# A change to a kernel

A Trainium2 kernel in raw Bass. Each change is traced through the code before it is run; then its result is given, and at the end why.

## The inputs

The reference program's inputs, by name, type and shape:

~~~text
L0_attn_x: float32 [8, 512, 128]
L0_attn_Wq: float32 [128, 128]
L0_attn_bq: float32 [128]
L0_attn_Wk: float32 [128, 128]
L0_attn_bk: float32 [128]
L0_attn_Wv: float32 [128, 128]
L0_attn_bv: float32 [128]
L0_attn_Wo: float32 [128, 128]
L0_attn_bo: float32 [128]
L0_ffn_W1: float32 [512, 128]
L0_ffn_b1: float32 [512]
L0_ffn_W2: float32 [128, 512]
L0_ffn_b2: float32 [128]
~~~

## The kernel

This version passes the check below. Parts that the changes do not touch are left out, as marked.

~~~python
from contextlib import ExitStack
import numpy as np
import concourse.bass as bass
from concourse import mybir
ALU = mybir.AluOpType
ACT = mybir.ActivationFunctionType
AX_X = mybir.AxisListType.X
F32 = mybir.dt.float32
F32R = mybir.dt.float32r
F16 = mybir.dt.float16
BF16 = mybir.dt.bfloat16
P = 128
B, S, D = 8, 512, 128
H = 16
DH = D // H
F = 512
T = S // P
FT = F // P
QUAD = 4
NQ = H // QUAD
NPAIR = H // 2
PARTS = 2
PROD = PARTS * PARTS * DH
ROWS_MAX = PROD + 1
ROWS_EXP = ROWS_MAX + PARTS
STEPS = NPAIR * T
QSTEPS = 2 * T
ALL_STEPS = B * STEPS
ALL_QUADS = B * NQ
LEAD = 12
PV_LAG = 3
RING = 4
UNITS = 3
WIN = 48
ODD = 16
LN_EPS = 1e-5
Q_EPS = 1e-5
SCALE = float(DH) ** -0.5
STACK_LANDED = 16 * 4
ROPE_STEPS = 5
SPLIT_STEPS = 2
CONST_DMAS = 10
AHEAD = {"ffn1": 2, "values": 1, "post": -1, "core": 0}
SIDE = {
# ... lines 45 to 54 left out
FIRST_SIDE = {0: ("attn_T", 0, 1, 0), 1: ("k", 0, 1, 0), 2: ("q", 0, 1, 0), 3: ("ffn1_T", 0, 2, 0),
              4: ("ffn1_up", 0, 2, 0), 6: ("ffn1_up", 1, 2, 0), 7: ("ffn1_up", 2, 2, 0), 8: ("ffn1_up", 3, 2, 0)}
STATS = {4: ("ffn1", 3), 9: ("ffn2", -1), 13: ("attn", 2)}
def on(kind, b):
    return {"ffn1": b + 2 < B, "values": b + 1 < B, "post": b > 0, "core": b < B}[kind]
def side_of(b, n):
    if b == 0 and n in FIRST_SIDE:
        return FIRST_SIDE[n]
    name, arg, kind = SIDE.get(n, (None, None, None))
    if name is None or not on(kind, b):
        return None
    if name == "max_T":
        quad = b * NQ + arg
        return (name, 0, quad, 0) if quad < ALL_QUADS else None
    return (name, arg, b + AHEAD[kind], 0)
def heads_copied_at(b, n):
    if n == 2 and b > 0:
        return b * 2 - 1
    if n == 18 and b < B:
        return b * 2
    return None
def ffn_uses(n, j, banks):
    return ([(f"{n}_T", 0, j, banks[0])] + [(f"{n}_up", f, j, banks[(1 + f) % 3]) for f in range(FT)]
            + [(f"{n}_down", t, j, banks[(1 + FT) % 3]) for t in range(T)])
PROLOGUE = (ffn_uses("ffn1", 0, (0, 1, 2)) + [("attn_T", 0, 0, 0), ("k", 0, 0, 1), ("q", 0, 0, 2), ("v", 0, 0, 0)]
            + ffn_uses("ffn1", 1, (1, 2, 0)))
EPILOGUE = ([("heads_T", 1, B - 1, 0), ("out_T", 0, B - 1, 1), ("out", 0, B - 1, 2)]
            + ffn_uses("ffn2", B - 1, (0, 1, 2)))
FILL = {("ffn1_T", 0, 0): 4, ("ffn1_up", 0, 0): 8, ("attn_T", 0, 0): 20, ("k", 0, 0): 6, ("v", 0, 0): 6,
        ("ffn1_up", 0, 1): 6, ("ffn1_down", 0, 1): 4}
FILL_FIRST = 20
FILL_BEFORE_MAX = 24
FILL_BETWEEN_MAX = 2
FILL_BEFORE_EXP = 16
TAIL_FILL = {("out_T", 0): 6, ("out", 0): 6, ("ffn2_T", 0): 30, ("ffn2_up", 0): 10, ("ffn2_down", 0): 6}
def max_use(k):
    return k if k < LEAD else LEAD + 2 * (k - LEAD) + 1
def exp_use(n):
    return LEAD + (2 * n if n < ALL_STEPS - LEAD else n + ALL_STEPS - LEAD)
def user_of(use):
    if use < LEAD:
        return "max", use
    n, half = divmod(use - LEAD, 2)
    if n < ALL_STEPS - LEAD:
        return ("max", n + LEAD) if half else ("exp", n)
    return "exp", use - LEAD - (ALL_STEPS - LEAD)
def wait(engine, semaphore, value):
    if value > 0:
        engine.wait_ge(semaphore, value)
def macaron_layer(nc, x, wq, bq, wk, bk, wv, bv, wo, bo, w1, b1, w2, b2, ident, rope_cos, rope_sin, out):
    with ExitStack() as ctx:
        def sb(name, shape, dt=F32):
            return ctx.enter_context(nc.sbuf_tensor(name, shape, dt))
        def psum(name, shape, dt=F32):
            return ctx.enter_context(nc.psum_tensor(name, shape, dt))
        def sem(name):
            return ctx.enter_context(nc.semaphore(name))
        resid = sb("resid", [P, B * T, D])
# ... lines 113 to 116 left out
        hidden = sb("hidden", [P, FT, S])
        w1_raw = sb("w1_raw", [P, F])
        w2_raw = sb("w2_raw", [P, FT, D])
        w1_q = sb("w1_q", [P, F], F16)
        w2_q = sb("w2_q", [P, FT, D])
        w_proj = sb("w_proj", [P, 4, D])
        b1_col = sb("b1_col", [P, FT])
        bqk_col = sb("bqk_col", [P, 2])
        rows = sb("rows", [P, 3, D])
        b2_half = sb("b2_half", [P, 1, D])
        bv_rows = sb("bv_rows", [P, T, D])
        ident_f = sb("ident_f", [P, P])
        ones_f = sb("ones_f", [P, P])
# ... lines 130 to 133 left out
        minus_half = sb("minus_half", [P, T])
        normed = {n: sb(f"normed_{n}", [P, T, D]) for n in ("ffn1", "attn", "ffn2")}
        stats = {n: sb(f"stats_{n}", [P, T, 6]) for n in normed}
        mean_var = {n: sb(f"mean_var_{n}", [P, T, 2]) for n in normed}
        var_eps = {n: sb(f"var_eps_{n}", [P, T]) for n in normed}
        rstd = {n: sb(f"rstd_{n}", [P, T]) for n in normed}
        xb = {n: sb(f"xb_{n}", [P, T, D]) for n in ("ffn1", "out", "ffn2")}
        is_low, is_high = (xb[n][:].rearrange("p t d -> p (t d)") for n in ("out", "ffn2"))
        x_hi = sb("x_hi", [P, S], F16)
        x_lo = sb("x_lo", [P, S], F16)
# ... lines 144 to 154 left out
        heads = sb("heads", [P, S])
        sums_inv = sb("sums_inv", [P, T, NPAIR])
        attn_out = sb("attn_out", [P, T, 2, NPAIR * DH])
        attn_T = sb("attn_T", [P, S])
        unit = psum("unit", [P, UNITS, 2, S])
        heads_acc = psum("heads_acc", [P, S])
        side = psum("side", [P, S])
        scratch = {n: nc.dram_tensor(f"{n}_scratch", [2, PARTS, PARTS, P, S], F32, kind="Internal").ap() for n in "qk"}
# ... lines 163 to 184 left out
        s_rstd = {n: sem(f"rstd_ready_{n}") for n in normed}
        s_normed = {n: sem(f"normed_{n}_ready") for n in normed}
        s_xb = {n: sem(f"xb_{n}_ready") for n in xb}
        s_T = {n: sem(f"normed_T_{n}_in_psum") for n in normed}
        s_hi = {n: sem(f"x_hi_{n}_ready") for n in ("ffn1", "ffn2")}
        s_lo = {n: sem(f"x_lo_{n}_ready") for n in ("ffn1", "ffn2")}
        s_up = {n: sem(f"up_{n}_in_psum") for n in ("ffn1", "ffn2")}
        s_hid = {n: sem(f"hidden_{n}_ready") for n in ("ffn1", "ffn2")}
        s_down = {n: sem(f"down_{n}_in_psum") for n in ("ffn1", "ffn2")}
        s_x1 = sem("x1_ready")
        s_x2 = sem("x2_ready")
        s_y = sem("y_ready")
# ... lines 197 to 206 left out
        s_scores = sem("scores_in_psum")
        s_max = sem("maxima_done")
        s_split = sem("max_split_steps")
        s_maxT_psum = sem("max_T_in_psum")
        s_maxT = sem("max_T_ready")
        s_maxrow = sem("max_rows_landed")
        s_scoresT = sem("scores_T_in_psum")
        s_exp = sem("probs_ready")
        s_pv = sem("heads_acc_steps")
        s_heads = sem("heads_ready")
        s_headsT = sem("heads_T_in_psum")
        s_inv = sem("sums_inv_ready")
        s_attn = sem("attn_out_ready")
        s_outT_psum = sem("attn_T_in_psum")
        s_outT = sem("attn_T_ready")
        s_out_psum = sem("out_in_psum")
        s_stored = sem("y_stored")
        def bank_of(b):
            return side[:] if b == 0 else unit[:, UNITS - 1, b - 1, :]
        def tokens_of(b):
            return bank_of(b).rearrange("p (t d) -> p t d", t=T)
        def unit_of(use):
            return unit[:, use % UNITS, :, :]
        def unit_free(use):
            if use < UNITS:
                return None
            what, n = user_of(use - UNITS)
            return (s_max if what == "max" else s_exp), n + 1
        def bank_taken(name, arg, index, _):
            if name == "max_T":
                return s_maxT, index + 1
            if name == "heads_T":
                return s_attn, index * 2 + arg + 1
            if name in ("q", "k"):
                return s_qk[name], index + 1
            if name in ("ffn1_up", "ffn2_up"):
                return s_hid[name[:4]], index * FT + (arg + 1)
            if name in ("ffn1_T", "ffn2_T"):
                return s_lo[name[:4]], index + 1
            return {"attn_T": s_xT, "v": s_v, "out_T": s_outT, "out": s_x2,
                    "ffn1_down": s_x1, "ffn2_down": s_y}[name], index + 1
        def stacked(j, g):
            return (s_stack_first, STACK_LANDED) if j == 0 and g == 0 else (s_stack[j % 2], (j // 2 + 1) * STACK_LANDED)
        block = ctx.enter_context(nc.Block())
        def batch_rows(j):
            return resid[:, j * T:(j + 1) * T, :]
        def rotate_begin(engine, n, j):
            done = j * ROPE_STEPS
            engine.wait_ge(s_qk[n], j + 1)
            wait(engine, s_rope[n], done)
            engine.tensor_tensor(rope_a[n][:], qk[n][:], cos_t[:], ALU.mult).then_inc(s_rope[n], 1)
        def rotate_end(engine, n, j):
            done = j * ROPE_STEPS
            engine.wait_ge(s_swap[n], (j + 1) * 32)
            engine.tensor_tensor(rope_b[n][:], qk_swap[n][:], sin_t[:], ALU.mult).then_inc(s_rope[n], 1)
            engine.wait_ge(s_rope[n], done + 2)
            engine.tensor_tensor(rope_a[n][:], rope_a[n][:], rope_b[n][:], ALU.add).then_inc(s_rope[n], 1)
            engine.wait_ge(s_rope[n], done + 3)
            wait(engine, s_scratch[n], j * 16 * PARTS)
            engine.tensor_scalar(qk_parts[n][:, 0, :], rope_a[n][:], 1.0, 0.0, ALU.mult, ALU.add).then_inc(s_rope[n], 1)
            engine.wait_ge(s_rope[n], done + 4)
            engine.tensor_tensor(qk_parts[n][:, 1, :], rope_a[n][:], qk_parts[n][:, 0, :].bitcast(F32),
                                 ALU.subtract).then_inc(s_rope[n], 1)
        @block.sync
        def _(sp):
            sp.dma_start(resid[:, 0:T, :], x[0].rearrange("(p t) d -> p t d", t=T)).then_inc(s_x0, 16)
            sp.dma_start(ident_f[:], ident).then_inc(s_ident, 16)
            sp.dma_start(b1_col[:], b1).then_inc(s_b1, 16)
            sp.dma_start(rows[:, 2, :], b2.partition_broadcast(P)).then_inc(s_b2, 16)
            for n, w in enumerate((wq, wk, wv, wo)):
                sp.dma_start(w_proj[:, n, :], w).then_inc(s_const, 16)
            for n, bias in enumerate((bq, bk)):
                sp.dma_start(bqk_col[:, n:n + 1], bias).then_inc(s_const, 16)
            sp.dma_start(cos_t[:], rope_cos).then_inc(s_const, 16)
            sp.dma_start(sin_t[:], rope_sin).then_inc(s_const, 16)
            for n, bias in enumerate((bv, bo)):
                sp.dma_start(rows[:, n, :], bias.partition_broadcast(P)).then_inc(s_const, 16)
            for j in range(1, B):
                sp.dma_start(resid[:, j * T:(j + 1) * T, :], x[j].rearrange("(p t) d -> p t d", t=T)).then_inc(s_x, 16)
            def swap(n, j):
                sp.wait_ge(s_qk[n], j + 1)
                sp.dma_start(qk_swap[n][0:P // 2, :], qk[n][P // 2:P, :]).then_inc(s_swap[n], 16)
                sp.dma_start(qk_swap[n][P // 2:P, :], qk[n][0:P // 2, :]).then_inc(s_swap[n], 16)
            def to_scratch(n, j):
                if j > 1:
                    sp.wait_ge(*stacked(j - 2, NQ - 1))
                for c in range(PARTS):
                    sp.wait_ge(s_rope[n], j * ROPE_STEPS + ROPE_STEPS - PARTS + c + 1)
                    to = scratch[n][j % 2, c, :, :, :] if n == "q" else scratch[n][j % 2, :, c, :, :]
                    part = qk_parts[n][:, c, :].bitcast(F32).unsqueeze(1).to_broadcast([P, PARTS, S])
                    sp.dma_start(to.rearrange("c p t -> p c t"), part).then_inc(s_scratch[n], 16)
            def stack(j, hs, landed):
                for n in "qk":
                    sp.wait_ge(s_scratch[n], (j + 1) * 16 * PARTS)
                wait(sp, s_scoresT, (j - 1) * STEPS)
                for e in range(2):
                    for n, tile in (("k", k_stack), ("q", q_stack)):
                        products = scratch[n][j % 2].rearrange("q k (d e h) t -> (q k d) e (h t)", d=DH, e=2)
                        sp.dma_start(tile[64 * e:64 * e + PROD, j % 2, hs, :].bitcast(F32).rearrange("p h t -> p (h t)"),
                                     products[:, e, hs.start * S:hs.stop * S]).then_inc(landed, 16)
            def max_row(quad):
                g = quad % NQ
                sp.wait_ge(s_maxT, quad + 1)
                for e in range(2):
                    sp.dma_start(q_stack[64 * e + ROWS_MAX:64 * e + ROWS_EXP, quad // NQ % 2, g * 2:(g + 1) * 2, :].bitcast(F32),
                                 max_T[e * PARTS * QSTEPS:(e + 1) * PARTS * QSTEPS, :]).then_inc(s_maxrow, 16)
            sp.wait_ge(s_rows_fill, 64)
            swap("k", 0)
            swap("q", 0)
# ... lines 316 to 319 left out
            max_row(0)
            for b in range(B + 1):
                if b == 0:
                    swap("k", 1)
                    swap("q", 1)
                if on("values", b):
                    to_scratch("k", b + 1)
                if b < B:
                    max_row(b * NQ + 1)
                if on("values", b):
                    to_scratch("q", b + 1)
                    stack(b + 1, slice(0, NPAIR), s_stack[(b + 1) % 2])
                if b < B:
                    max_row(b * NQ + 2)
                    max_row(b * NQ + 3)
                if b > 0:
                    sp.wait_ge(s_y, b)
                    sp.dma_start(out[b - 1].rearrange("(p t) d -> p t d", t=T), batch_rows(b - 1)).then_inc(s_stored, 16)
                if on("ffn1", b):
                    swap("k", b + 2)
                if on("values", b):
                    max_row((b + 1) * NQ)
                if on("ffn1", b):
                    swap("q", b + 2)
            sp.wait_ge(s_stored, 16 * B)
        @block.tensor
        def _(pe):
            def scores_of(k):
                if k >= ALL_STEPS:
                    return
                quad, r = divmod(k, QSTEPS)
                pair = (quad % NQ) * 2 + r // T
                t = r % T
                if r == 0:
                    pe.wait_ge(*stacked(*divmod(quad, NQ)))
                if (free := unit_free(max_use(k))) is not None:
                    pe.wait_ge(*free)
                to = unit_of(max_use(k))
                for e in range(2):
                    part = slice(64 * e, 64 * e + ROWS_MAX)
                    mm = pe.matmul(to[:, e, :], q_stack[part, quad // NQ % 2, pair, t * P:(t + 1) * P],
                                   k_stack[part, quad // NQ % 2, pair, :],
                                   start=True, stop=True)
                mm.then_inc(s_scores, 1)
            def scores_T_of(n):
                quad, r = divmod(n, QSTEPS)
# ... lines 366 to 371 left out
                for e in range(2):
                    part = slice(64 * e, 64 * e + ROWS_EXP)
                    mm = pe.matmul(to[:, e, :], k_stack[part, quad // NQ % 2, pair, kt * P:(kt + 1) * P],
                                   q_stack[part, quad // NQ % 2, pair, :],
                                   start=True, stop=True)
                mm.then_inc(s_scoresT, 1)
            def values(burst):
                quad, kt = divmod(burst, T)
                b, g = divmod(quad, NQ)
                half, odd = divmod(g, 2)
                pe.wait_ge(s_exp, 2 * (burst + 1))
                if kt == 0 and not odd:
                    pe.wait_ge(s_v, b + 1)
                    wait(pe, s_heads, quad // 2)
                for j in range(QUAD):
                    at = (kt * 2 + half) * QUAD + j
                    mm = pe.matmul(heads_acc[32 * j:32 * j + 32, :], v_heads[:, b % 2, at, ODD * odd:ODD * odd + 32],
                                   probs[:, burst % RING, j, :], start=(kt == 0 and not odd), stop=(kt == T - 1 and odd == 1))
                mm.then_inc(s_pv, 1)
            held = [None, None, None]
            def side_work(use):
                if use is None:
                    return
                name, arg, index, b = use
                if held[b] is not None and not (name.endswith("_down") and arg):
                    pe.wait_ge(*bank_taken(*held[b]))
                held[b] = use
                to = bank_of(b)
                which = name.split("_")[0]
                if name == "max_T":
                    pe.wait_ge(s_split, (index + 1) * SPLIT_STEPS)
                    pe.transpose(to[0:2 * PARTS * QSTEPS, 0:P], max_parts[:].bitcast(F32).rearrange("p e c n -> p (e c n)"),
                                 ident_f[:]).then_inc(s_maxT_psum, 1)
                elif name == "heads_T":
                    pe.wait_ge(s_heads, index * 2 + arg + 1)
                    for t in range(T):
                        mm = pe.transpose(to[:, t * P:(t + 1) * P], heads[:, t * P:(t + 1) * P], ident_f[:])
                    mm.then_inc(s_headsT, 1)
                elif name == "out_T":
                    pe.wait_ge(s_attn, (index + 1) * 2)
                    for t in range(T):
                        mm = pe.transpose(to[:, t * P:(t + 1) * P], attn_out[:, t, :, :].rearrange("p g d -> p (g d)"), ident_f[:])
                    mm.then_inc(s_outT_psum, 1)
                elif name in ("ffn1_T", "attn_T", "ffn2_T"):
                    pe.wait_ge(s_normed[which], (index + 1) * T)
                    for t in range(T):
                        mm = pe.transpose(to[:, t * P:(t + 1) * P], normed[which][:, t, :], ident_f[:])
                    mm.then_inc(s_T[which], 1)
                elif name in ("q", "k"):
                    pe.wait_ge(s_xT, index + 1)
                    pe.matmul(to, w_proj[:, "qk".index(name), :], x_T[:], start=True, stop=True).then_inc(s_qk_psum[name], 1)
                elif name in ("v", "out"):
                    lhs, w = (x_T, 2) if name == "v" else (attn_T, 3)
                    pe.wait_ge(s_xT if name == "v" else s_outT, index + 1)
                    for t in range(T):
                        mm = pe.matmul(to[:, t * P:(t + 1) * P], lhs[:, t * P:(t + 1) * P], w_proj[:, w, :],
                                       start=True, stop=True)
                    mm.then_inc(s_v_psum if name == "v" else s_out_psum, 1)
                elif name.endswith("_up"):
                    pe.wait_ge(s_lo[which], index + 1)
                    for n, part in enumerate((x_hi, x_lo)):
                        mm = pe.matmul(to, w1_q[:, arg * P:(arg + 1) * P], part[:], start=(n == 0), stop=(n == 1))
                    mm.then_inc(s_up[which], 1)
                elif name.endswith("_down"):
                    if arg == 0:
                        pe.wait_ge(s_hid[which], (index + 1) * FT)
                    for n in range(FT):
                        mm = pe.matmul(to[:, arg * P:(arg + 1) * P], hidden[:, n, arg * P:(arg + 1) * P],
                                       w2_q[:, n, :], start=(n == 0), stop=(n == FT - 1))
                    if arg == T - 1:
                        mm.then_inc(s_down[which], 1)
            def fill(count):
                some = ones_f[:].bitcast(BF16)
                for _ in range(count):
                    pe.matmul(heads_acc[:, 0:2 * P], some[:, 0:P], some, start=True, stop=True)
            pe.wait_ge(s_ones, 1)
            fill(FILL_FIRST)
            pe.wait_ge(s_abs, 2)
            pe.matmul(side[:, 0:2], ones_f[:], abs_sum[:], start=True, stop=True).then_inc(s_gamma, 1)
            pe.wait_ge(s_thr, 1)
            pe.wait_ge(s_ident, 16)
            for use in PROLOGUE:
                if use[:3] == ("ffn1_up", 0, 0):
                    pe.wait_ge(s_wq, 1)
                if use[:3] == ("ffn1_down", 0, 0):
                    pe.wait_ge(s_wq, 2)
                if use[0] == "k":
                    pe.wait_ge(s_const, 16 * CONST_DMAS)
                fill(FILL.get(use[:3], 0))
                side_work(use)
            fill(FILL_BEFORE_MAX)
            pe.wait_ge(s_rows_fill, 64)
            pe.wait_ge(*bank_taken(*held[1]))
            pe.wait_ge(*bank_taken(*held[2]))
            for k in range(LEAD):
                if k == LEAD - 2:
                    side_work(("max_T", 0, 0, 0))
                scores_of(k)
                fill(FILL_BETWEEN_MAX)
            fill(FILL_BEFORE_EXP)
            pe.wait_ge(s_v_fill, 2)
            for n in range(ALL_STEPS + 2):
                if n < ALL_STEPS:
                    scores_T_of(n)
                scores_of(n + LEAD)
                if n < ALL_STEPS:
                    side_work(side_of(*divmod(n, STEPS)))
                if n >= PV_LAG and (n - PV_LAG) % 2 == 0:
                    values((n - PV_LAG) // 2)
            held[1] = held[2] = None
            pe.wait_ge(s_exp, ALL_STEPS)
            for use in EPILOGUE:
                if use[0] != "heads_T":
                    fill(TAIL_FILL.get(use[:2], 0))
                side_work(use)
        @block.scalar
        def _(act):
            def side_part(use):
                if use is None:
                    return
                name, arg, index, b = use
                of = bank_of(b)
                which = name.split("_")[0]
                if name == "max_T":
                    act.wait_ge(s_maxT_psum, index + 1)
                    wait(act, s_maxrow, index * 32)
                    act.activation(max_T[:], of[0:2 * PARTS * QSTEPS, 0:P], ACT.Copy).then_inc(s_maxT, 1)
                elif name == "attn_T":
                    act.wait_ge(s_T["attn"], index + 1)
                    act.activation(x_T[:], of, ACT.Copy).then_inc(s_xT, 1)
                elif name in ("ffn1_T", "ffn2_T"):
                    act.wait_ge(s_T[which], index + 1)
                    act.activation(x_hi[:], of, ACT.Copy).then_inc(s_hi[which], 1)
                elif name in ("q", "k"):
                    act.wait_ge(s_qk_psum[name], index + 1)
                    wait(act, s_rope[name], index * ROPE_STEPS)
                    n = "qk".index(name)
                    act.activation(qk[name][:], of, ACT.Identity, bias=bqk_col[:, n:n + 1]).then_inc(s_qk[name], 1)
                elif name.endswith("_up"):
                    act.wait_ge(s_up[which], index * FT + (arg + 1))
                    act.activation(hidden[:, arg, :], of, ACT.Relu, bias=b1_col[:, arg:arg + 1]).then_inc(s_hid[which], 1)
                elif name == "out_T":
                    act.wait_ge(s_outT_psum, index + 1)
                    act.activation(attn_T[:], of, ACT.Copy).then_inc(s_outT, 1)
            def exps(n):
                burst, pp = divmod(n, 2)
                if pp == 0:
                    wait(act, s_pv, burst - RING + 1)
                act.wait_ge(s_scoresT, n + 1)
                act.activation(probs[:, burst % RING, 2 * pp:2 * pp + 2, :], unit_of(exp_use(n)), ACT.Exp,
                               scale=SCALE).then_inc(s_exp, 1)
            def take_heads(half):
                act.wait_ge(s_pv, (half + 1) * 2 * T)
                wait(act, s_headsT, half)
                act.activation(heads[:], heads_acc[:], ACT.Copy).then_inc(s_heads, 1)
            act.dma_start(w1_raw[:], w1).then_inc(s_w1, 16)
            act.dma_start(w2_raw[:], w2.rearrange("(n p) d -> p n d", p=P)).then_inc(s_w2, 16)
            act.wait_ge(s_row_values, 2)
            for tile, values, count in ((k_stack, minus_rows, ROWS_EXP - PROD), (q_stack, zero_row, 1)):
                for e in range(2):
                    to = tile[64 * e + PROD:64 * e + PROD + count, :, :, :].bitcast(F32).rearrange("p b h t -> p (b h) t")
                    act.dma_start(to, values[:].unsqueeze(1).to_broadcast([count, 2 * NPAIR, S])).then_inc(s_rows_fill, 16)
            act.wait_ge(s_w1, 16)
            act.activation(hidden[:, 0, :], w1_raw[:], ACT.Abs, accum_out=abs_sum[:, 0:1]).then_inc(s_abs, 1)
            act.wait_ge(s_w2, 16)
            act.activation(hidden[:, 1, :], w2_raw[:].rearrange("p n d -> p (n d)"), ACT.Abs,
                           accum_out=abs_sum[:, 1:2]).then_inc(s_abs, 1)
            act.wait_ge(s_b1, 16)
            for use in PROLOGUE:
                if use[0] == "k":
                    act.wait_ge(s_const, 16 * CONST_DMAS)
                side_part(use)
            side_part(("max_T", 0, 0, 0))
            for n in range(ALL_STEPS):
                b, step = divmod(n, STEPS)
                if (half := heads_copied_at(b, step)) is not None:
                    take_heads(half)
                exps(n)
                side_part(side_of(b, step))
            take_heads(B * 2 - 1)
            for use in EPILOGUE:
                side_part(use)
        @block.vector
        def _(dve):
            def ln_stats(n, j):
                if n == "ffn1":
                    dve.wait_ge(*((s_x0, 16) if j == 0 else (s_x, 16 * (B - 1))))
                else:
                    dve.wait_ge(s_x1 if n == "attn" else s_x2, j + 1)
                for t in range(T):
                    dve.bn_stats(stats[n][:, t, :], resid[:, j * T + t, :]).then_inc(s_stats[n], 1)
                dve.wait_ge(s_stats[n], (j + 1) * T)
                wait(dve, s_normed[n], j * T)
                for t in range(T):
                    dve.bn_aggr(mean_var[n][:, t, :], stats[n][:, t, :]).then_inc(s_var[n], 1)
            def max_of(k):
                if k >= ALL_STEPS:
                    return
                quad, r = divmod(k, QSTEPS)
                dve.wait_ge(s_scores, k + 1)
                if r == 0:
                    wait(dve, s_split, (quad - 1) * SPLIT_STEPS)
                dve.tensor_reduce(maxima[:, quad % 2, :, r], unit_of(max_use(k)), AX_X, ALU.max).then_inc(s_max, 1)
            def side_part(use):
                if use is None:
                    return
                name, arg, index, b = use
                which = name.split("_")[0]
                if name == "heads_T":
                    half = index * 2 + arg
                    per_head = bank_of(b).rearrange("p (t h c) -> p t h c", t=T, c=ODD)
                    dve.wait_ge(s_headsT, half + 1)
                    dve.reciprocal(sums_inv[:], per_head[:, :, :, DH]).then_inc(s_inv, 1)
                    dve.wait_ge(s_inv, half + 1)
                    dve.tensor_tensor(attn_out[:, :, arg, :].rearrange("p t (h c) -> p t h c", c=DH), per_head[:, :, :, 0:DH],
                                      sums_inv[:].unsqueeze(3).to_broadcast([P, T, NPAIR, DH]), ALU.mult).then_inc(s_attn, 1)
                elif name in ("ffn1_T", "ffn2_T"):
                    dve.wait_ge(s_hi[which], index + 1)
                    dve.tensor_tensor(x_lo[:], bank_of(b), x_hi[:], ALU.subtract).then_inc(s_lo[which], 1)
                elif name == "v":
                    dve.wait_ge(s_v_psum, index + 1)
                    wait(dve, s_pv, (index - 1) * (NQ * T))
                    to = v_heads[:, index % 2, :, :].rearrange("p h (k c) -> p h k c", c=ODD)[:, :, 0:3:2, 0:DH]
                    dve.tensor_tensor(to, bank_of(b).rearrange("p (h k c) -> p h k c", k=2, c=DH),
                                      bv_rows[:].rearrange("p t (h k c) -> p (t h) k c", k=2, c=DH), ALU.add).then_inc(s_v, 1)
                elif name == "out":
                    dve.wait_ge(s_out_psum, index + 1)
                    dve.wait_ge(s_xb["out"], index + 1)
                    dve.tensor_tensor(batch_rows(index), tokens_of(b), xb["out"][:], ALU.add).then_inc(s_x2, 1)
                elif name.endswith("_down") and arg == T - 1:
                    dve.wait_ge(s_down[which], index + 1)
                    dve.wait_ge(s_xb[which], index + 1)
                    dve.tensor_tensor(batch_rows(index), tokens_of(b), xb[which][:], ALU.add)\
                       .then_inc(s_x1 if which == "ffn1" else s_y, 1)
# ... lines 606 to 614 left out
            dve.wait_ge(s_thr, 1)
            dve.tensor_scalar(thr[:, 1, :], thr[:, 0, :], 0.5, None, ALU.mult).then_inc(s_thr, 1)
            dve.tensor_scalar(thr[:, 2, :], thr[:, 0, :], -0.5, None, ALU.mult).then_inc(s_thr, 1)
            dve.wait_ge(s_thr, 3)
            dve.tensor_scalar(is_low, w1_raw[:], thr[:, 2, 0:1], None, ALU.is_lt).then_inc(s_thr, 1)
            dve.wait_ge(s_thr, 4)
            dve.scalar_tensor_tensor(out=w1_q[:], in0=w1_raw[:], scalar=thr[:, 1, 0:1], in1=is_low,
                                     op0=ALU.is_gt, op1=ALU.subtract).then_inc(s_wq, 1)
            side_part(PROLOGUE[0])
            dve.wait_ge(s_wq, 1)
            w2_flat = w2_raw[:].rearrange("p n d -> p (n d)")
            dve.tensor_scalar(is_low, w2_flat, thr[:, 2, 1:2], 0.5, ALU.is_lt, ALU.mult).then_inc(s_thr, 1)
            dve.tensor_scalar(is_high, w2_flat, thr[:, 1, 1:2], 0.5, ALU.is_gt, ALU.mult).then_inc(s_thr, 1)
            dve.wait_ge(s_thr, 6)
            dve.tensor_tensor(w2_q[:].rearrange("p n d -> p (n d)"), is_high, is_low, ALU.subtract).then_inc(s_wq, 1)
            for use in PROLOGUE[1:]:
                if use[0] == "v":
                    dve.wait_ge(s_const, 16 * CONST_DMAS)
                    dve.tensor_copy(bv_rows[:], rows[:, 0:1, :].to_broadcast([P, T, D])).then_inc(s_bv, 1)
                    rotate_begin(dve, "k", 0)
                    dve.wait_ge(s_v_fill, 2)
                    dve.wait_ge(s_bv, 1)
                side_part(use)
                if use[0] == "v":
                    rotate_end(dve, "k", 0)
                if use[0] == "ffn1_down" and use[1] == T - 1:
                    ln_stats("attn", use[2])
                    ln_stats("ffn1", use[2] + 1)
            for k in range(LEAD):
                max_of(k)
            for n in range(ALL_STEPS):
                b, step = divmod(n, STEPS)
                max_of(n + LEAD)
                side_part(side_of(b, step))
                which, ahead = STATS.get(step, (None, None))
                if which is not None and 0 <= b + ahead < B:
                    ln_stats(which, b + ahead)
            for use in EPILOGUE:
                side_part(use)
                if use[0] == "out":
                    ln_stats("ffn2", B - 1)
        @block.gpsimd
        def _(pool):
            def ln_rstd(n, j):
                pool.wait_ge(s_var[n], (j + 1) * T)
                wait(pool, s_rstd[n], j)
                pool.tensor_scalar(var_eps[n][:], mean_var[n][:, :, 1], LN_EPS, None, ALU.add).then_inc(s_vareps[n], 1)
                pool.wait_ge(s_vareps[n], j + 1)
                wait(pool, s_normed[n], j * T)
                pool.tensor_tensor(rstd[n][:], var_eps[n][:], minus_half[:], ALU.pow).then_inc(s_rstd[n], 1)
            def ln_apply(n, j):
                pool.wait_ge(s_rstd[n], j + 1)
                wait(pool, s_T[n], j)
                for t in range(T):
                    pool.tensor_scalar(normed[n][:, t, :], resid[:, j * T + t, :], mean_var[n][:, t, 0:1],
                                       rstd[n][:, t:t + 1], ALU.subtract, ALU.mult).then_inc(s_normed[n], 1)
            def add_bias(n, j):
                before, used, bias = {"ffn1": (None, s_x1, b2_half[:]), "out": (s_x1, s_x2, rows[:, 1:2, :]),
                                      "ffn2": (s_x2, s_y, b2_half[:])}[n]
                if before is None:
                    pool.wait_ge(*((s_x0, 16) if j == 0 else (s_x, 16 * (B - 1))))
                else:
                    pool.wait_ge(before, j + 1)
                wait(pool, used, j)
                pool.tensor_tensor(xb[n][:], batch_rows(j), bias.to_broadcast([P, T, D]), ALU.add).then_inc(s_xb[n], 1)
            def split_max(quad):
                pool.wait_ge(s_max, (quad + 1) * QSTEPS)
                wait(pool, s_maxT_psum, quad)
                whole = maxima[:, quad % 2, :, :]
                pool.tensor_scalar(max_parts[:, :, 0, :], whole, 1.0, 0.0, ALU.mult, ALU.add).then_inc(s_split, 1)
                pool.wait_ge(s_split, quad * SPLIT_STEPS + 1)
                pool.tensor_tensor(max_parts[:, :, 1, :], whole, max_parts[:, :, 0, :].bitcast(F32),
                                   ALU.subtract).then_inc(s_split, 1)
            pool.wait_ge(s_minus_half, 1)
            ln_rstd("ffn1", 0)
# ... lines 690 to 693 left out
            pool.wait_ge(s_v_fill, 1)
            pool.memset(v_heads[:].rearrange("p b h w -> p (b h) w")[:, :, DH:WIN:2 * ODD], 1.0).then_inc(s_v_fill, 1)
            ln_rstd("attn", 0)
            ln_apply("attn", 0)
            ln_rstd("ffn1", 1)
            ln_apply("ffn1", 1)
            rotate_begin(pool, "q", 0)
            rotate_end(pool, "q", 0)
            add_bias("ffn1", 1)
            ln_rstd("attn", 1)
            ln_apply("attn", 1)
            split_max(0)
            ln_rstd("ffn1", 2)
            ln_apply("ffn1", 2)
            rotate_begin(pool, "k", 1)
            for b in range(B + 1):
                if on("values", b):
                    rotate_end(pool, "k", b + 1)
                    rotate_begin(pool, "q", b + 1)
                if on("post", b):
                    add_bias("out", b - 1)
                if b < B:
                    split_max(b * NQ + 1)
                if on("values", b):
                    rotate_end(pool, "q", b + 1)
                if on("ffn1", b):
                    add_bias("ffn1", b + 2)
                if on("post", b):
                    ln_rstd("ffn2", b - 1)
                if b < B:
                    split_max(b * NQ + 2)
                if on("post", b):
                    ln_apply("ffn2", b - 1)
                if on("ffn1", b):
                    ln_rstd("attn", b + 2)
                    ln_apply("attn", b + 2)
                if b < B:
                    split_max(b * NQ + 3)
                if on("post", b):
                    add_bias("ffn2", b - 1)
                if b + 3 < B:
                    ln_rstd("ffn1", b + 3)
                    ln_apply("ffn1", b + 3)
                if on("values", b):
                    split_max((b + 1) * NQ)
                if on("ffn1", b):
                    rotate_begin(pool, "k", b + 2)
def kernel(**inputs):
    import concourse.bacc as bacc
    from concourse.bass_utils import run_bass_kernel_spmd
    def given(name, transpose=False):
        a = np.asarray(inputs[name])
        return np.ascontiguousarray(a.T if transpose else a)
    order = np.arange(D).reshape(2, 2, QUAD, DH).transpose(0, 2, 1, 3).reshape(-1)
    position = (np.arange(P)[None, :] * T + np.arange(T)[:, None]).reshape(-1).astype(np.float32)
    qk_order = np.arange(D).reshape(NPAIR, 2, DH // 2, 2).transpose(3, 2, 1, 0).reshape(-1)
    channel = qk_order % DH
    inv_freq = (1.0 / np.float32(10000.0) ** (np.arange(0, DH, 2, dtype=np.float32) / np.float32(DH))).astype(np.float32)
    theta = (position[None, :] * inv_freq[channel // 2][:, None]).astype(np.float32)
    sign = np.where(channel % 2 == 0, -1.0, 1.0).astype(np.float32)[:, None]
    arrays = {
        "x": given("L0_attn_x"),
        "wq": np.ascontiguousarray(given("L0_attn_Wq", True)[:, qk_order]),
        "bq": np.ascontiguousarray(given("L0_attn_bq")[qk_order].reshape(D, 1)),
        "wk": np.ascontiguousarray(given("L0_attn_Wk", True)[:, qk_order]),
        "bk": np.ascontiguousarray(given("L0_attn_bk")[qk_order].reshape(D, 1)),
        "wv": np.ascontiguousarray(given("L0_attn_Wv", True)[:, order]), "bv": np.ascontiguousarray(given("L0_attn_bv")[order]),
        "wo": np.ascontiguousarray(given("L0_attn_Wo", True)[order, :]), "bo": given("L0_attn_bo"),
        "w1": given("L0_ffn_W1", True), "b1": np.ascontiguousarray(given("L0_ffn_b1").reshape(FT, P).T),
        "w2": given("L0_ffn_W2", True), "b2": given("L0_ffn_b2"),
        "ident": np.eye(P, dtype=np.float32),
        "rope_cos": np.cos(theta), "rope_sin": sign * np.sin(theta),
    }
    nc = bacc.Bacc("TRN2", target_bir_lowering=False, num_devices=1)
    args = [nc.dram_tensor(f"in_{n}", a.shape, mybir.dt.from_np(a.dtype), kind="ExternalInput").ap()
            for n, a in arrays.items()]
    out = nc.dram_tensor("out_y", (B, S, D), F32, kind="ExternalOutput").ap()
    macaron_layer(nc, *args, out)
    r = run_bass_kernel_spmd(nc, [{f"in_{n}": a for n, a in arrays.items()}], core_ids=[0])
    return r.results[0]["out_y"]
~~~

## The check

Each version is built for the chip and then run in the instruction-level simulator with its race detector on. The run must end, and the outputs must be finite and agree with the reference within bounds. A version can fail by a data race, a semaphore race, a deadlock, NaN or inf, wrong values, a read of memory that it has not written, or a refusal by the build. The simulator fills memory that was never written with NaN and refuses most reads of bytes that still belong to an earlier tile.

## Change 1, to the kernel above

~~~diff
--- before.py
+++ after.py
@@ -78,15 +78,17 @@
             + [(f"{n}_down", t, j, banks[(1 + FT) % 3]) for t in range(T)])
 PROLOGUE = (ffn_uses("ffn1", 0, (0, 1, 2)) + [("attn_T", 0, 0, 0), ("k", 0, 0, 1), ("q", 0, 0, 2), ("v", 0, 0, 0)]
             + ffn_uses("ffn1", 1, (1, 2, 0)))
-EPILOGUE = ([("heads_T", 1, B - 1, 0), ("out_T", 0, B - 1, 1), ("out", 0, B - 1, 2)]
-            + ffn_uses("ffn2", B - 1, (0, 1, 2)))
 FILL = {("ffn1_T", 0, 0): 4, ("ffn1_up", 0, 0): 8, ("attn_T", 0, 0): 20, ("k", 0, 0): 6, ("v", 0, 0): 6,
         ("ffn1_up", 0, 1): 6, ("ffn1_down", 0, 1): 4}
 FILL_FIRST = 20
 FILL_BEFORE_MAX = 24
 FILL_BETWEEN_MAX = 2
 FILL_BEFORE_EXP = 16
-TAIL_FILL = {("out_T", 0): 6, ("out", 0): 6, ("ffn2_T", 0): 30, ("ffn2_up", 0): 10, ("ffn2_down", 0): 6}
+END_FILL_HEADS = 4
+END_FILL_OUT = 4
+END_FILL_NORM = 24
+END_FILL_SPLIT = 8
+END_FILL_HIDDEN = 6
 def max_use(k):
     return k if k < LEAD else LEAD + 2 * (k - LEAD) + 1
 def exp_use(n):
@@ -221,8 +223,29 @@
         s_outT = sem("attn_T_ready")
         s_out_psum = sem("out_in_psum")
         s_stored = sem("y_stored")
+        s_end_heads = sem("end_heads_ready")
+        s_end_headsT = sem("end_heads_T_in_psum")
+        s_end_inv = sem("end_sums_inv_ready")
+        s_end_attn = sem("end_attn_out_ready")
+        s_end_outT_psum = sem("end_attn_T_in_psum")
+        s_end_outT = sem("end_attn_T_ready")
+        s_end_out = sem("end_out_in_psum")
+        s_end_x2 = sem("end_x2_ready")
+        s_end_stats = sem("end_stats_done")
+        s_end_var = sem("end_var_ready")
+        s_end_vareps = sem("end_var_eps_ready")
+        s_end_rstd = sem("end_rstd_ready")
+        s_end_normed = sem("end_normed_ready")
+        s_end_T = sem("end_normed_T_in_psum")
+        s_end_hi = sem("end_x_hi_ready")
+        s_end_lo = sem("end_x_lo_ready")
+        s_end_up = sem("end_up_in_psum")
+        s_end_hid = {n: sem(f"end_hidden_ready_{n}") for n in ("act", "dve")}
+        s_end_xb = sem("end_xb_ready")
+        s_end_down = sem("end_down_in_psum")
+        s_end_y = sem("end_y_ready")
         def bank_of(b):
-            return side[:] if b == 0 else unit[:, UNITS - 1, b - 1, :]
+            return side[:] if b == 0 else unit[:, UNITS - 1 - (b - 1) // 2, (b - 1) % 2, :]
         def tokens_of(b):
             return bank_of(b).rearrange("p (t d) -> p t d", t=T)
         def unit_of(use):
@@ -247,6 +270,11 @@
                     "ffn1_down": s_x1, "ffn2_down": s_y}[name], index + 1
         def stacked(j, g):
             return (s_stack_first, STACK_LANDED) if j == 0 and g == 0 else (s_stack[j % 2], (j // 2 + 1) * STACK_LANDED)
+        last = B - 1
+        ends = [slice(h * T // 2, (h + 1) * T // 2) for h in range(2)]
+        end_columns = [slice(h * S // 2, (h + 1) * S // 2) for h in range(2)]
+        def end_up_bank(h, f):
+            return bank_of(1 + 2 * h + f // 2)[:, f % 2 * (S // 2):(f % 2 + 1) * (S // 2)]
         block = ctx.enter_context(nc.Block())
         def batch_rows(j):
             return resid[:, j * T:(j + 1) * T, :]
@@ -332,7 +360,7 @@
                 if b < B:
                     max_row(b * NQ + 2)
                     max_row(b * NQ + 3)
-                if b > 0:
+                if 0 < b < B:
                     sp.wait_ge(s_y, b)
                     sp.dma_start(out[b - 1].rearrange("(p t) d -> p t d", t=T), batch_rows(b - 1)).then_inc(s_stored, 16)
                 if on("ffn1", b):
@@ -341,7 +369,10 @@
                     max_row((b + 1) * NQ)
                 if on("ffn1", b):
                     swap("q", b + 2)
-            sp.wait_ge(s_stored, 16 * B)
+            for h, ts in enumerate(ends):
+                sp.wait_ge(s_end_y, h + 1)
+                sp.dma_start(out[last].rearrange("(p t) d -> p t d", t=T)[:, ts, :], batch_rows(last)[:, ts, :]).then_inc(s_stored, 16)
+            sp.wait_ge(s_stored, 16 * (B + 1))
         @block.tensor
         def _(pe):
             def scores_of(k):
@@ -443,7 +474,11 @@
             def fill(count):
                 some = ones_f[:].bitcast(BF16)
                 for _ in range(count):
-                    pe.matmul(heads_acc[:, 0:2 * P], some[:, 0:P], some, start=True, stop=True)
+                    pe.matmul(bank_of(6)[:, 0:2 * P], some[:, 0:P], some, start=True, stop=True)
+            def end_fill(count):
+                some = ones_f[:].bitcast(BF16)
+                for _ in range(count):
+                    pe.matmul(bank_of(6)[:, 0:2 * P], some[:, 0:P], some, start=True, stop=True)
             pe.wait_ge(s_ones, 1)
             fill(FILL_FIRST)
             pe.wait_ge(s_abs, 2)
@@ -478,12 +513,49 @@
                     side_work(side_of(*divmod(n, STEPS)))
                 if n >= PV_LAG and (n - PV_LAG) % 2 == 0:
                     values((n - PV_LAG) // 2)
-            held[1] = held[2] = None
+            pe.wait_ge(*bank_taken(*held[0]))
             pe.wait_ge(s_exp, ALL_STEPS)
-            for use in EPILOGUE:
-                if use[0] != "heads_T":
-                    fill(TAIL_FILL.get(use[:2], 0))
-                side_work(use)
+            for h, ts in enumerate(ends):
+                pe.wait_ge(s_end_heads, h + 1)
+                for n, t in enumerate(range(ts.start, ts.stop)):
+                    mm = pe.transpose(bank_of(h)[:, n * P:(n + 1) * P], heads[:, t * P:(t + 1) * P], ident_f[:])
+                mm.then_inc(s_end_headsT, 1)
+            end_fill(END_FILL_HEADS)
+            for h, ts in enumerate(ends):
+                pe.wait_ge(s_end_attn, h + 1)
+                for n, t in enumerate(range(ts.start, ts.stop)):
+                    mm = pe.transpose(bank_of(2 + h)[:, n * P:(n + 1) * P], attn_out[:, t, :, :].rearrange("p g d -> p (g d)"),
+                                      ident_f[:])
+                mm.then_inc(s_end_outT_psum, 1)
+            end_fill(END_FILL_OUT)
+            for h, ts in enumerate(ends):
+                pe.wait_ge(s_end_outT, h + 1)
+                for n, t in enumerate(range(ts.start, ts.stop)):
+                    mm = pe.matmul(bank_of(4 + h)[:, n * P:(n + 1) * P], attn_T[:, t * P:(t + 1) * P], w_proj[:, 3, :],
+                                   start=True, stop=True)
+                mm.then_inc(s_end_out, 1)
+            end_fill(END_FILL_NORM)
+            for h, ts in enumerate(ends):
+                pe.wait_ge(s_end_normed, ts.stop)
+                for n, t in enumerate(range(ts.start, ts.stop)):
+                    mm = pe.transpose(bank_of(6 - 6 * h)[:, n * P:(n + 1) * P], normed["ffn2"][:, t, :], ident_f[:])
+                mm.then_inc(s_end_T, 1)
+            end_fill(END_FILL_SPLIT)
+            for h, cols in enumerate(end_columns):
+                pe.wait_ge(s_end_lo, h + 1)
+                for f in range(FT):
+                    for n, part in enumerate((x_hi, x_lo)):
+                        mm = pe.matmul(end_up_bank(h, f), w1_q[:, f * P:(f + 1) * P], part[:, cols], start=(n == 0), stop=(n == 1))
+                    mm.then_inc(s_end_up, 1)
+            end_fill(END_FILL_HIDDEN)
+            for h, ts in enumerate(ends):
+                for n in ("act", "dve"):
+                    pe.wait_ge(s_end_hid[n], (h + 1) * FT // 2)
+                for n, t in enumerate(range(ts.start, ts.stop)):
+                    for f in range(FT):
+                        mm = pe.matmul(bank_of(5 + h)[:, n * P:(n + 1) * P], hidden[:, f, t * P:(t + 1) * P], w2_q[:, f, :],
+                                       start=(f == 0), stop=(f == FT - 1))
+                mm.then_inc(s_end_down, 1)
         @block.scalar
         def _(act):
             def side_part(use):
@@ -548,9 +620,24 @@
                     take_heads(half)
                 exps(n)
                 side_part(side_of(b, step))
-            take_heads(B * 2 - 1)
-            for use in EPILOGUE:
-                side_part(use)
+            act.wait_ge(s_pv, B * NQ * T)
+            act.wait_ge(s_headsT, B * 2 - 1)
+            for h, cols in enumerate(end_columns):
+                act.activation(heads[:, cols], heads_acc[:, cols], ACT.Copy).then_inc(s_end_heads, 1)
+            act.wait_ge(s_out_psum, B - 1)
+            for h, cols in enumerate(end_columns):
+                act.wait_ge(s_end_outT_psum, h + 1)
+                act.activation(attn_T[:, cols], bank_of(2 + h)[:, 0:S // 2], ACT.Copy).then_inc(s_end_outT, 1)
+            act.wait_ge(s_up["ffn2"], (B - 1) * FT)
+            for h, cols in enumerate(end_columns):
+                act.wait_ge(s_end_T, h + 1)
+                act.activation(x_hi[:, cols], bank_of(6 - 6 * h)[:, 0:S // 2], ACT.Copy).then_inc(s_end_hi, 1)
+            act.wait_ge(s_down["ffn2"], B - 1)
+            for h, cols in enumerate(end_columns):
+                act.wait_ge(s_end_up, h * FT + FT // 2)
+                for f in range(FT // 2):
+                    act.activation(hidden[:, f, cols], end_up_bank(h, f), ACT.Relu, bias=b1_col[:, f:f + 1])\
+                       .then_inc(s_end_hid["act"], 1)
         @block.vector
         def _(dve):
             def ln_stats(n, j):
@@ -649,10 +736,48 @@
                 which, ahead = STATS.get(step, (None, None))
                 if which is not None and 0 <= b + ahead < B:
                     ln_stats(which, b + ahead)
-            for use in EPILOGUE:
-                side_part(use)
-                if use[0] == "out":
-                    ln_stats("ffn2", B - 1)
+            dve.wait_ge(s_outT_psum, B - 1)
+            for h, ts in enumerate(ends):
+                dve.wait_ge(s_end_headsT, h + 1)
+                per_head = bank_of(h)[:, 0:S // 2].rearrange("p (t h c) -> p t h c", t=T // 2, c=ODD)
+                dve.reciprocal(sums_inv[:, ts, :], per_head[:, :, :, DH]).then_inc(s_end_inv, 1)
+                dve.wait_ge(s_end_inv, h + 1)
+                dve.tensor_tensor(attn_out[:, ts, 1, :].rearrange("p t (h c) -> p t h c", c=DH), per_head[:, :, :, 0:DH],
+                                  sums_inv[:, ts, :].unsqueeze(3).to_broadcast([P, T // 2, NPAIR, DH]), ALU.mult)\
+                   .then_inc(s_end_attn, 1)
+            dve.wait_ge(s_xb["out"], B)
+            dve.wait_ge(s_normed["ffn2"], last * T)
+            for h, ts in enumerate(ends):
+                dve.wait_ge(s_end_out, h + 1)
+                dve.tensor_tensor(batch_rows(last)[:, ts, :], bank_of(4 + h)[:, 0:S // 2].rearrange("p (t d) -> p t d", d=D),
+                                  xb["out"][:, ts, :], ALU.add).then_inc(s_end_x2, 1)
+                dve.wait_ge(s_end_x2, h + 1)
+                for t in range(ts.start, ts.stop):
+                    dve.bn_stats(stats["ffn2"][:, t, :], resid[:, last * T + t, :]).then_inc(s_end_stats, 1)
+                dve.wait_ge(s_end_stats, ts.stop)
+                for t in range(ts.start, ts.stop):
+                    dve.bn_aggr(mean_var["ffn2"][:, t, :], stats["ffn2"][:, t, :]).then_inc(s_end_var, 1)
+            dve.wait_ge(s_T["ffn2"], last)
+            for h, ts in enumerate(ends):
+                dve.wait_ge(s_end_rstd, h + 1)
+                for t in range(ts.start, ts.stop):
+                    dve.tensor_scalar(normed["ffn2"][:, t, :], resid[:, last * T + t, :], mean_var["ffn2"][:, t, 0:1],
+                                      rstd["ffn2"][:, t:t + 1], ALU.subtract, ALU.mult).then_inc(s_end_normed, 1)
+            dve.wait_ge(s_up["ffn2"], last * FT)
+            for h, cols in enumerate(end_columns):
+                dve.wait_ge(s_end_hi, h + 1)
+                dve.tensor_tensor(x_lo[:, cols], bank_of(6 - 6 * h)[:, 0:S // 2], x_hi[:, cols], ALU.subtract).then_inc(s_end_lo, 1)
+            dve.wait_ge(s_down["ffn2"], last)
+            for h, cols in enumerate(end_columns):
+                dve.wait_ge(s_end_up, (h + 1) * FT)
+                for f in range(FT // 2, FT):
+                    dve.tensor_scalar(hidden[:, f, cols], end_up_bank(h, f), b1_col[:, f:f + 1], 0.0, ALU.add, ALU.max)\
+                       .then_inc(s_end_hid["dve"], 1)
+            dve.wait_ge(s_end_xb, 1)
+            for h, ts in enumerate(ends):
+                dve.wait_ge(s_end_down, h + 1)
+                dve.tensor_tensor(batch_rows(last)[:, ts, :], bank_of(5 + h)[:, 0:S // 2].rearrange("p (t d) -> p t d", d=D),
+                                  xb["ffn2"][:, ts, :], ALU.add).then_inc(s_end_y, 1)
         @block.gpsimd
         def _(pool):
             def ln_rstd(n, j):
@@ -706,7 +831,7 @@
             ln_rstd("ffn1", 2)
             ln_apply("ffn1", 2)
             rotate_begin(pool, "k", 1)
-            for b in range(B + 1):
+            for b in range(B):
                 if on("values", b):
                     rotate_end(pool, "k", b + 1)
                     rotate_begin(pool, "q", b + 1)
@@ -738,6 +863,17 @@
                     split_max((b + 1) * NQ)
                 if on("ffn1", b):
                     rotate_begin(pool, "k", b + 2)
+            add_bias("out", last)
+            pool.wait_ge(s_rstd["ffn2"], last)
+            pool.wait_ge(s_normed["ffn2"], last * T)
+            for h, ts in enumerate(ends):
+                pool.wait_ge(s_end_var, ts.stop)
+                pool.tensor_scalar(var_eps["ffn2"][:, ts], mean_var["ffn2"][:, ts, 1], LN_EPS, None, ALU.add).then_inc(s_end_vareps, 1)
+                pool.wait_ge(s_end_vareps, h + 1)
+                pool.tensor_tensor(rstd["ffn2"][:, ts], var_eps["ffn2"][:, ts], minus_half[:, ts], ALU.pow).then_inc(s_end_rstd, 1)
+            pool.wait_ge(s_end_x2, 2)
+            pool.wait_ge(s_y, last)
+            pool.tensor_tensor(xb["ffn2"][:], batch_rows(last), b2_half[:].to_broadcast([P, T, D]), ALU.add).then_inc(s_end_xb, 1)
 def kernel(**inputs):
     import concourse.bacc as bacc
     from concourse.bass_utils import run_bass_kernel_spmd
~~~

### Trace

1. The diff, in order.
   - Constants: `EPILOGUE` and `TAIL_FILL` go; five `END_FILL_*` counts come.
   - 22 semaphores `s_end_*` are added, counting both in `s_end_hid`.
   - `bank_of(b)` now reaches b = 1..6 over all of `unit`. New helpers are `last`, `ends`, `end_columns` and `end_up_bank`.
   - SP: the last store moves out of the loop as two halves; the final wait becomes 16 * (B + 1).
   - PE: `fill` now writes `bank_of(6)` instead of `heads_acc`. `end_fill` is new and writes the same bank. The tail is rewritten in halves.
   - ACT, DVE and Pool: tails are rewritten in halves. Pool's loop now has B trips, followed by a tail.

2. Bank map. `unit` is [P, 3, 2, 512] fp32, six 2 KiB banks; `heads_acc` and `side` are the other two.
   - b=1 is unit[2,0] and b=2 is unit[2,1], the same as before.
   - b=3 is unit[1,0] and b=4 is unit[1,1].
   - b=5 is unit[0,0] and b=6 is unit[0,1].
   - No index leaves the tensor, and PROLOGUE uses only b = 0, 1, 2, so its banks do not move.

3. `fill` in the prologue. It writes `bank_of(6)[:, 0:2 * P]`, which is unit[0,1] columns 0..255. Operands are the bf16 view of `ones_f`, 128 stationary columns by 256 moving columns, legal. Does anything else use unit[0,1] before the maxima? PROLOGUE uses `side`, unit[2,0] and unit[2,1], and the gamma matmul uses `side`. Through `fill(FILL_BEFORE_MAX)` the bank has no other user, so these fills are harmless.

4. `fill` between the first scores. The loop is `for k in range(LEAD): ... scores_of(k); fill(FILL_BETWEEN_MAX)` with FILL_BETWEEN_MAX = 2.
   - k=0: `max_use(0)` = 0, so `unit_of(0)` is unit[0,:,:]. `unit_free(0)` is None. Two matmuls write unit[0,0] and unit[0,1], and the second raises `s_scores` to 1. PE then issues two fills into unit[0,1] columns 0..255 with no wait.
   - DVE: `dve.wait_ge(s_scores, k + 1)`, then `tensor_reduce(maxima[...], unit_of(max_use(k)), ...)`, which reads both banks of unit 0.
   - Is there a wait on `s_max` before the fill? `fill` has none. The first PE wait on `s_max` is inside `scores_of(3)`, value 1, three trips later. So six fills, those after k = 0, 1 and 2, are unordered with `max_of(0)`.
   - k=3 reuses unit 0 after `s_max` >= 1, and the fills after k = 3, 4, 5 are again unordered with `max_of(3)`. k=6 and k=9 repeat this, and `fill(FILL_BEFORE_EXP)` adds 16 more while step 9's maxima may be unread.
   
   The old target `heads_acc` had no reader until `values` had run. The new one is live. The Trainium skill's PSUM page says a TensorE write and a VectorE read in one bank and quadrant at once raise a collision and must be ordered by a semaphore. Here both bytes and bank coincide, on every schedule of the issue order. This is a fault.

5. What would the overwritten values do? `start=True` replaces 256 score columns with finite sums of ones. The maxima feed only the shift in the exponent, so the numeric effect may be small. The unordered access exists regardless of the value.

6. The steady loop contains no `fill`, and after it PE waits for `s_exp` >= ALL_STEPS = 8*32 = 256. Every score use is released then: the final exps come after all maxima. `bank_taken(*held[0])` also guards `side`. `held[1]` and `held[2]` were waited on before the maxima. The first tail transposes into banks 0 and 1 are therefore ordered.

7. `end_fill` in the tail. END_FILL_HEADS, OUT and NORM write unit[0,1] while banks 0..5 carry data, so they touch no reader. Then the normed transposes go to `bank_of(6 - 6 * h)`: h=0 is bank 6, h=1 is bank 0. `s_end_T` rises to 1 and then 2. `end_fill(END_FILL_SPLIT)` follows with 8 matmuls over bank 6 columns 0..255, exactly the half 0 transposes. ACT reads them after `s_end_T` >= 1 into `x_hi`, and DVE reads them after `s_end_hi` >= 1 into `x_lo`. PE's wait on `s_end_lo` comes only after the fills. This is a second unordered write, and here x_hi or x_lo of half 0 would be built from ones, giving wrong values too.

8. Up and down banks. `end_up_bank(0, f)` gives banks 1, 1, 2, 2 and h=1 gives 3, 3, 4, 4. ACT waits `s_end_up` >= 2 (then 6) and reads bank 1 (then 3) while PE writes bank 2 (then 4). DVE waits 4 (then 8) before reading bank 2 (then 4). Different banks, so no conflict. A `start=True` on the second group in a bank clears only bits, and the first group is already finished. Down uses bank 5 (read by the x2 add before `s_end_normed`) and bank 6 (read before `s_end_lo`). Both are closed.

9. Counts in the tail. Stores: seven in the loop (b = 1..7) plus two halves, 9 * 16 = 144 = 16 * (B + 1). `s_xb["out"]`: seven in Pool's loop plus `add_bias("out", last)` makes 8 = B. `s_end_normed` reaches 2 and 4, `ts.stop`. `s_end_hid` reaches 2 and 4 on each engine, matching (h + 1) * FT // 2. `s_end_y` reaches 1 and 2. No wait exceeds its increments, so no deadlock from a short count appears.

10. In-place `resid`. DVE overwrites the last batch only after `s_xb["out"]` >= 8. Pool reads it again after `s_end_x2` >= 2, and the y add waits `s_end_xb`. `heads` is rewritten by ACT after `s_headsT` >= 15, the previous transposes. `mean_var` is guarded by `s_normed["ffn2"]` >= 28. These hold. Pool writes `var_eps` and `rstd` in disjoint columns, each wait matching its increment.

11. `scores_T_of` is partly left out, but it runs after the LEAD loop and cannot order the fills of step 4.

12. Weighing. The fills between the first scores write unit[0,1] with nothing ordering them against DVE's reduce of unit 0; this is met first and holds on every run. The tail's split fill is a second race over live transposes. Wrong values may follow, but the race detector should report the unordered PSUM access first. The forecast is a data race.

Verdict before the run: it fails with a data race (chance of passing: 3 in 100).

### Result

The version failed with a data race.

~~~text
PsumBankConflict: PSUM bank conflict (core 0): DVE READ(unit) and the earlier PE WRITE(unit) both use PSUM bank 1, partitions 0-31, and nothing orders them: the earlier instruction is PE instruction #177 and engine DVE is only synchronized with PE instructions through #167.
Prior Instruction I-591 :  PE Matmult out=[dt.float32@unit_set+512:[[3072, 128], [1, 256]]] in=[dt.bfloat16@ones_f_set:[[256, 128], [1, 256]], dt.bfloat16@ones_f_set:[[256, 128], [1, 128]]] start_tensor_calc=True stop_tensor_calc=True tile_size=(128, 128) tile_position=(0, 0) 
Current Instruction I-5053 : DVE TensorReduce wait:S[scores_in_psum]>=1 out=[dt.float32@maxima_set:[[32, 128], [8, 2]]] in=[dt.float32@unit_set:[[3072, 128], [512, 2], [1, 512]]] op=AluOpType.max axis=AxisListType.X  update:S[maxima_done]++1
~~~

## Trying a fix

Step 4 found it: PE #177 is a fill into unit+512, bank 1, while DVE's first TensorReduce, synchronized only through PE #167, reads that bank. Step 7's `end_fill` has the same slip. Both need a bank without pending readers: `heads_acc` before `values` and after `s_end_heads` reaches 2.

~~~diff
--- before.py
+++ after.py
@@ -475,9 +475,9 @@
                 some = ones_f[:].bitcast(BF16)
                 for _ in range(count):
-                    pe.matmul(bank_of(6)[:, 0:2 * P], some[:, 0:P], some, start=True, stop=True)
+                    pe.matmul(heads_acc[:, 0:2 * P], some[:, 0:P], some, start=True, stop=True)
             def end_fill(count):
                 some = ones_f[:].bitcast(BF16)
                 for _ in range(count):
-                    pe.matmul(bank_of(6)[:, 0:2 * P], some[:, 0:P], some, start=True, stop=True)
+                    pe.matmul(heads_acc[:, 0:2 * P], some[:, 0:P], some, start=True, stop=True)
             pe.wait_ge(s_ones, 1)
             fill(FILL_FIRST)
~~~

Every `fill` precedes the first `values`, whose opening matmuls start fresh sums. Every `end_fill` follows PE's wait for `s_end_heads` >= 2, after ACT's last read of `heads_acc`. Bank 6 then keeps the half 0 transposes until ACT and DVE read them. No count or allocation changes. The remaining risk is a fault elsewhere in the rewritten tail that the early stop hid; its printed waits and bank reuses appear closed. Chance of passing: 91 in 100.

The patched version passed the check.

The run passes the race detector and the value check in the simulator; it was not run on a chip. The patch cures the fault and adds no wait. It gives up the move of the fills to `bank_of(6)`, also for the tail fills other than `END_FILL_SPLIT`, although those had no pending reader there, and leaves `end_fill` a copy of `fill`. The two redirections were not tested apart.

## Why change 1 failed

The deciding rule is the PSUM page's in the Trainium skill: accesses by two engines to one bank and quadrant need a semaphore between them. `fill` holds no wait, so its target and the waits around each call must make it safe. In the first kernel that target was `heads_acc`, which has no reader until ACT takes the heads after `s_pv`.

A chip could be harmed too: by the same page such an overlap raises `PSUM_COLLISION` and spoils reads, and the fill can also overwrite unread scores (not run).

The trace in hindsight. Step 4 decided it, and the message confirms the unguarded fill and its reader. Step 7's second race, `end_fill(END_FILL_SPLIT)` over the half 0 transposes in `bank_of(6)`, is not in this message and was not run alone; the patched version does not have it, since those 8 matmuls now go to `heads_acc`. The passing run agrees with the order and counts of steps 8 to 10 in the simulator, as their code is unchanged. Step 5's small numeric effect stays open. Step 11 rests only on the place of the call, not on the left-out lines of `scores_T_of`.

To carry over. When a helper's matmuls are moved to another PSUM bank, check at every call site whether another engine reads or writes that bank and quadrant with nothing ordering the two, not just in the tail that the change rewrites.
